# A change to a kernel

A Trainium2 kernel in Tile for eight cores. Each change is traced through the code before it is run; then its result is given, and at the end why.

## The inputs

From the reference program:

~~~python
kernel_name = 'mk_flamingo_gated_d1_seqx_r2_539c44'
~~~

The reference program's inputs, by name, type and shape, before any split over the cores:

~~~text
x: bfloat16 [16, 256, 2048]
ctx_4096: bfloat16 [16, 256, 2048]
g_xattn: bfloat16 [1]
g_ffn: bfloat16 [1]
L0_xattn_Wq: bfloat16 [256, 256]
L0_xattn_bq: bfloat16 [256]
L0_xattn_Wk: bfloat16 [256, 256]
L0_xattn_bk: bfloat16 [256]
L0_xattn_Wv: bfloat16 [256, 256]
L0_xattn_bv: bfloat16 [256]
L0_xattn_Wo: bfloat16 [256, 256]
L0_xattn_bo: bfloat16 [256]
L0_ffn_router_weight: bfloat16 [64, 2048]
L0_ffn_router_bias: bfloat16 [64]
L0_ffn_expert_bias: bfloat16 [64, 2048]
~~~

## The kernel

This version passes the check below.

~~~python
from concourse import mybir
import concourse.bass as bass
import concourse.tile as tile
from concourse.libnrt import logical_to_physical_core_id
from concourse.masks import make_identity
from concourse.replica_groups import CoreAddress, get_dma_mask_from_physical
BF = mybir.dt.bfloat16
F32 = mybir.dt.float32
ENG = mybir.EngineType
ALU = mybir.AluOpType
ACT = mybir.ActivationFunctionType
C, T, E, NB = 256, 2048, 64, 2
HD = 32
QW, KW = 49, 64
NW = 42
NP = NW // 2
GRP = ((0, 4), (4, 4), (8, 4), (12, 3), (15, 3), (18, 3))
PADK = QW * (NW - 1) + KW
PADQ = QW * NW
EPS = 1e-5
DOWN = 2.0 ** -27
def input_shard_spec():
    b = (("core_a", "core_b", "hbm"), None, None)
    return {"x": b, "ctx_4096": b}
def route(arm):
    n4 = int(arm) // 128
    base = arm.logical - arm.logical % 8
    p0 = logical_to_physical_core_id(base, n4)
    t = CoreAddress.from_physical(p0)
    return t.pnc, t.rid, get_dma_mask_from_physical(int(arm) % 128, p0)
def kernel(tc, ins, outs):
    nc = tc.nc
    out = outs[0]
    x_d, c_d = ins["x"], ins["ctx_4096"]
    wd = {k: ins["L0_xattn_W" + k] for k in "qkvo"}
    bd = {k: ins["L0_xattn_b" + k] for k in "qkvo"}
    const = tc.alloc_tile_pool(name="const", bufs=1)
    work = tc.alloc_tile_pool(name="work", bufs=1)
    psum = tc.alloc_tile_pool(name="psum", bufs=1, space=bass.MemoryType.PSUM)
    def g_bank(shape, dt=F32):
        return psum.tile(shape, dt, name="g", bufs=6)
    land = [[const.tile([128, T], BF, name=f"land{s}_{r}")[:] if s >= 2 else nc.dram_tensor(f"land{s}_{r}", (128, T), BF, kind="Internal")[:, :]
             for r in range(1, 8)] for s in range(2 * NB)]
    ident = const.tile([128, 128], BF, name="ident")
    make_identity(nc, ident[:])
    xs, cs = [], []
    for b in range(NB):
        xs.append(const.tile([128, 2, T], BF, name=f"x{b}"))
        cs.append(const.tile([128, 2, PADK], BF, name=f"ctx{b}"))
    wraw = {}
    for k in "kvqo":
        wraw[k] = const.tile([128, 2, C], BF, name="wraw" + k)
    def load_w(eng, k):
        eng.dma_start(out=wraw[k][:], in_=wd[k][:, :].rearrange("(t p) c -> p t c", p=128))
    def load(dst, src, b, off, h):
        nc.sync.dma_start(out=dst[b][:, h, off:off + T], in_=src[b, h * 128:(h + 1) * 128, :])
    warm = const.tile([1, 1], F32, name="warm")
    nc.vector.memset(warm[:], 0.0)
    def load_half(dst, src, b, off, c):
        sl = slice(c * 1024, (c + 1) * 1024)
        nc.sync.dma_start(out=dst[b][:, :, off + c * 1024:off + (c + 1) * 1024], in_=src[b, :, sl].rearrange("(t p) c -> p t c", p=128))
    brow = {k: const.tile([2, 128], BF, name="brow" + k) for k in "qkvo"}
    for k in "kqvo":
        (nc.scalar if k == "k" else nc.gpsimd).dma_start(out=brow[k][:], in_=bd[k][:].rearrange("(t p) -> t p", p=128))
    load_w(nc.scalar, "k")
    load_half(cs, c_d, 0, 8, 0)
    load_half(cs, c_d, 0, 8, 1)
    load_w(nc.scalar, "q")
    load(xs, x_d, 0, 0, 0)
    load(xs, x_d, 0, 0, 1)
    load_w(nc.sync, "v")
    nc.scalar.activation(warm[:], warm[:], ACT.Exp)
    rw = const.tile([E, T], BF, name="rw")
    eb = const.tile([E + 1, T], BF, name="eb")
    for h in range(2):
        load(cs, c_d, 1, 8, h)
    load_w(nc.sync, "o")
    nc.sync.dma_start(out=rw[:], in_=ins["L0_ffn_router_weight"][:, :])
    for h in range(2):
        load(xs, x_d, 1, 0, h)
    nc.sync.dma_start(out=eb[0:E, :], in_=ins["L0_ffn_expert_bias"][:, :])
    bvr = const.tile([1, C], BF, name="bvr")
    nc.gpsimd.dma_start(out=bvr[:], in_=bd["v"][:].unsqueeze(0))
    gg = const.tile([128, 2], BF, name="gg")
    nc.gpsimd.dma_start(out=gg[:, 0:1], in_=ins["g_xattn"][:].partition_broadcast(128))
    nc.gpsimd.dma_start(out=gg[:, 1:2], in_=ins["g_ffn"][:].partition_broadcast(128))
    rbb = const.tile([128, E], BF, name="rbb")
    nc.gpsimd.dma_start(out=rbb[:], in_=ins["L0_ffn_router_bias"][:].partition_broadcast(128))
    for ct in cs:
        nc.vector.memset(ct[:, :, 0:8], 0.0)
        nc.vector.memset(ct[:, :, 8 + T:PADK], 0.0)
    band = const.tile([128, QW], BF, name="band")
    nc.gpsimd.memset(band[:], 1.0)
    for g in range(2):
        sl = band[g * KW:(g + 1) * KW, :]
        nc.gpsimd.affine_select(out=sl, in_=sl, pattern=[[-1, QW]], base=0, channel_multiplier=1, compare_op=ALU.is_ge, fill=0.0)
        nc.gpsimd.affine_select(out=sl, in_=sl, pattern=[[1, QW]], base=15, channel_multiplier=-1, compare_op=ALU.is_ge, fill=0.0)
    sel = const.tile([128, 9, 32], BF, name="sel")
    nc.vector.memset(sel[:], 0.0)
    nc.vector.memset(sel[:].rearrange("p a b -> p (a b)")[:, 0:8 * 33:33], DOWN)
    nc.vector.memset(sel[:, 8, 0:1], DOWN)
    nc.vector.memset(sel[:, 8, 8:32], DOWN)
    nc.vector.memset(sel[:, 0, 6:32], DOWN)
    rsel = const.tile([128, 8, 4, 32], BF, name="rsel")
    nc.gpsimd.memset(rsel[:], 0.0)
    nc.gpsimd.affine_select(out=rsel[:], in_=rsel[:], pattern=[[-1, 8], [-32, 4], [0, 32]], base=0, channel_multiplier=1, compare_op=ALU.not_equal, fill=1.0)
    onef = const.tile([128, 128], BF, name="onef")
    nc.vector.memset(onef[:], 1.0)
    mhalf = const.tile([128, 2], F32, name="mhalf")
    nc.vector.memset(mhalf[:], -0.5)
    padi = const.tile([1, 2, KW], BF, name="padi")
    nc.vector.memset(padi[:], 0.0)
    nc.vector.memset(padi[:, 0, 0:8], 1.0)
    nc.vector.memset(padi[:, 1, 8 + T - QW * (NW - 1):KW], 1.0)
    consts = []
    wT = {}
    def transpose_w(k):
        ps = g_bank([128, 2, C], BF)
        for ot in range(2):
            for ct in range(2):
                nc.tensor.transpose(ps[:, ct, ot * 128:(ot + 1) * 128], wraw[k][:, ot, ct * 128:(ct + 1) * 128], ident[:])
        return ps
    def weight(k):
        ps = transpose_w(k)
        wT[k] = const.tile([128, 2, C], BF, name="wT" + k)
        nc.scalar.copy(wT[k][:], ps[:])
    bcol = const.tile([128, 4, 2], BF, name="bcol")
    bias = const.tile([128, 4, 2], F32, name="bias")
    def bias_columns(ks):
        ps = g_bank([128, 4, 2], BF)
        for i, k in enumerate("qkvo"):
            if k in ks:
                nc.tensor.transpose(ps[:, i, :], brow[k][:], ident[0:2, 0:2])
                nc.scalar.copy(bcol[:, i, :], ps[:, i, :])
                nc.scalar.copy(bias[:, i, :], ps[:, i, :])
    nbv = const.tile([1, C], BF, name="nbv")
    nc.vector.tensor_scalar(out=nbv[:], in0=bvr[:], scalar1=-1.0, scalar2=None, op0=ALU.mult)
    tg = const.tile([128, 2], F32, name="tg")
    nc.scalar.activation(tg[:], gg[:], ACT.Tanh)
    tgd = const.tile([128, 1], F32, name="tgd")
    nc.vector.tensor_scalar(out=tgd[:], in0=tg[:, 0:1], scalar1=DOWN, scalar2=None, op0=ALU.mult)
    def late_consts():
        nc.vector.memset(eb[E:E + 1, :], 1.0)
        ps = transpose_w("o")
        wT["o"] = const.tile([128, 2, C], BF, name="wTo")
        nc.vector.tensor_scalar(out=wT["o"][:], in0=ps[:], scalar1=tgd[:], scalar2=None, op0=ALU.mult)
        yield "c"
        ps = g_bank([128, 2])
        for ot in range(2):
            for ct in range(2):
                nc.tensor.matmul(ps[:, ot:ot + 1], lhsT=wT["o"][:, ct, ot * 128:(ot + 1) * 128], rhs=bcol[:, 2, ct:ct + 1], start=ct == 0, stop=ct == 1)
        bo2 = const.tile([128, 2], F32, name="bo2")
        nc.vector.tensor_scalar(out=bo2[:], in0=ps[:], scalar1=1.0 / DOWN, scalar2=None, op0=ALU.mult)
        nc.vector.scalar_tensor_tensor(out=bo2[:], in0=bias[:, 3, :], scalar=tg[:, 0:1], in1=bo2[:], op0=ALU.mult, op1=ALU.add)
        yield "c"
        wrT = const.tile([128, 16, E], BF, name="wrT")
        ps = g_bank([128, 16, E], BF)
        for j in range(16):
            nc.tensor.transpose(ps[:, j, :], rw[:, j * 128:(j + 1) * 128], ident[0:E, 0:E])
        nc.vector.tensor_copy(wrT[:], ps[:])
        yield "c"
        yield "c"
        sumw = const.tile([128, E], F32, name="sumw")
        ps = g_bank([128, E])
        for j in range(16):
            nc.tensor.matmul(ps[:], lhsT=onef[:], rhs=wrT[:, j, :], start=j == 0, stop=j == 15)
        nc.vector.tensor_copy(sumw[:], ps[:])
        consts.extend((bo2, wrT, sumw))
        yield "c"
    def stats(src, ct, mv):
        st = work.tile([128, 4, 6], F32, name="st", bufs=2)
        for j in range(4):
            nc.vector.bn_stats(out=st[:, j, :], in_=src[:, ct, j * 512:(j + 1) * 512])
        nc.vector.bn_aggr(out=mv[:, ct, :], in_=st[:])
    def rstd_of(mv):
        r = work.tile([128, 2], F32, name="rstd", bufs=4)
        nc.vector.tensor_scalar(out=r[:], in0=mv[:, :, 1], scalar1=EPS, scalar2=None, op0=ALU.add)
        nc.gpsimd.tensor_tensor(out=r[:], in0=r[:], in1=mhalf[:], op=ALU.pow)
        return r
    kps = [const.tile([128, 2, PADK], BF, name=f"kp{b}") for b in range(NB)]
    vps = [const.tile([128, NP, C], BF, name=f"vp{b}") for b in range(NB)]
    qps = [const.tile([128, 2, PADQ], BF, name=f"qp{b}") for b in range(NB)]
    def proj(b):
        ct_, x_, kp, vp, qp = cs[b], xs[b], kps[b], vps[b], qps[b]
        nc.gpsimd.memset(kp[:, :, 0:8], 0.0)
        nc.gpsimd.memset(kp[:, :, 8 + T:PADK], 0.0)
        nc.gpsimd.memset(qp[:, :, T:PADQ], 0.0)
        for j in range(4):
            for ot in range(2):
                ps = g_bank([128, 512])
                for ct in range(2):
                    nc.tensor.matmul(ps[:], lhsT=wT["k"][:, ct, ot * 128:(ot + 1) * 128], rhs=ct_[:, ct, 8 + j * 512:8 + (j + 1) * 512], start=ct == 0, stop=ct == 1)
                nc.scalar.activation(kp[:, ot, 8 + j * 512:8 + (j + 1) * 512], ps[:], ACT.Identity, bias=bias[:, 1, ot:ot + 1])
                yield "k"
        mv = work.tile([128, 2, 2], F32, name="mv1", bufs=2)
        for ct in range(2):
            stats(x_, ct, mv)
        r = rstd_of(mv)
        wqs = work.tile([128, 2, C], BF, name="wqs", bufs=2)
        mhl = work.tile([128, 2, 2], BF, name="mhl", bufs=2)
        for ct in range(2):
            nc.vector.tensor_scalar(out=wqs[:, ct, :], in0=wT["q"][:, ct, :], scalar1=r[:, ct:ct + 1], scalar2=None, op0=ALU.mult)
        nc.vector.tensor_copy(mhl[:, :, 0], mv[:, :, 0])
        nc.vector.tensor_tensor(out=mhl[:, :, 1], in0=mv[:, :, 0], in1=mhl[:, :, 0], op=ALU.subtract)
        qb = work.tile([128, 2], F32, name="qb", bufs=2)
        ps = g_bank([128, 2, 2])
        for ot in range(2):
            for ct in range(2):
                nc.tensor.matmul(ps[:, ot, :], lhsT=wqs[:, ct, ot * 128:(ot + 1) * 128], rhs=mhl[:, ct, :], start=ct == 0, stop=ct == 1)
        nc.vector.tensor_tensor(out=qb[:], in0=bias[:, 0, :], in1=ps[:, :, 0], op=ALU.subtract)
        nc.vector.tensor_tensor(out=qb[:], in0=qb[:], in1=ps[:, :, 1], op=ALU.subtract)
        def q_chunk(j):
            for ot in range(2):
                ps = g_bank([128, 512])
                for ct in range(2):
                    nc.tensor.matmul(ps[:], lhsT=wqs[:, ct, ot * 128:(ot + 1) * 128], rhs=x_[:, ct, j * 512:(j + 1) * 512], start=ct == 0, stop=ct == 1)
                nc.scalar.activation(qp[:, ot, j * 512:(j + 1) * 512], ps[:], ACT.Identity, bias=qb[:, ot:ot + 1])
                yield (b, "q", j, ot)
        yield from q_chunk(0)
        for i0 in range(0, NP, 2):
            n = min(2, NP - i0)
            ps = g_bank([128, 2, C])
            for i in range(n):
                p = i0 + i
                pad = {0: 0, NP - 1: 1}.get(p)
                for ct in range(2):
                    for g in range(2):
                        t0 = (2 * p + g) * QW
                        nc.tensor.matmul(ps[g * KW:(g + 1) * KW, i, :], lhsT=ct_[:, ct, t0:t0 + KW], rhs=wT["v"][:, ct, :], start=ct == 0, stop=ct == 1 and (pad is None or pad != g),
                                         tile_position=(0, g * KW))
                if pad is not None:
                    nc.tensor.matmul(ps[pad * KW:(pad + 1) * KW, i, :], lhsT=padi[:, pad, :], rhs=nbv[:], start=False, stop=True, tile_position=(0, pad * KW))
            (nc.vector.tensor_copy if i0 % 4 else nc.scalar.copy)(vp[:, i0:i0 + n, :], ps[:, 0:n, :])
            yield (b, "v", i0)
        for j in range(1, 4):
            yield from q_chunk(j)
    def scores(b, k):
        kp, qp = kps[b], qps[b]
        p0, n_ = GRP[k]
        n = n_ * QW
        S = [g_bank([128, 512]) for r in range(4)]
        for hh in range(2):
            for i in range(n_):
                for r in range(4):
                    for g in range(2):
                        w = 2 * (p0 + i) + g
                        nc.tensor.matmul(S[r][g * KW:(g + 1) * KW, hh * n + i * QW:hh * n + (i + 1) * QW], lhsT=kp[r * HD:(r + 1) * HD, hh, w * QW:w * QW + KW],
                                         rhs=qp[r * HD:(r + 1) * HD, hh, w * QW:(w + 1) * QW], start=True, stop=True, tile_position=(r * HD, g * KW))
        P = []
        for r in range(4):
            p = work.tile([128, 2 * n], BF, name="p", bufs=8)
            nc.scalar.activation(p[:], S[r][:, 0:2 * n], ACT.Exp, scale=HD ** -0.5)
            pv = p[:].rearrange("p (w q) -> p w q", q=QW)
            nc.gpsimd.tensor_tensor(out=pv, in0=pv, in1=band[:].unsqueeze(1).to_broadcast([128, 2 * n_, QW]), op=ALU.mult)
            P.append(p)
        return P
    def mix(b, k, P):
        vp, qp = vps[b], qps[b]
        p0, n_ = GRP[k]
        n = n_ * QW
        o = psum.tile([128, 1024], F32, name="o", bufs=1)
        d = o[:, 448:576].rearrange("p (g q) -> p g q", g=2)[:, :, 0:QW]
        for i in range(n_):
            for hh in range(2):
                for r in range(4):
                    h = 4 * hh + r
                    for g in range(2):
                        nc.tensor.matmul(o[r * HD:(r + 1) * HD, g * 576 + hh * n + i * QW:g * 576 + hh * n + (i + 1) * QW], lhsT=vp[g * KW:(g + 1) * KW, p0 + i, h * HD:(h + 1) * HD],
                                         rhs=P[r][g * KW:(g + 1) * KW, hh * n + i * QW:hh * n + (i + 1) * QW], start=True, stop=True, tile_position=(g * KW, r * HD))
        for m in range(2 * n_):
            for r in range(4):
                for g in range(2):
                    nc.tensor.matmul(d[r * HD:(r + 1) * HD, g, :], lhsT=sel[g * KW:(g + 1) * KW, 8 if m == 0 and n_ == 4 else m, :],
                                     rhs=P[r][g * KW:(g + 1) * KW, m * QW:(m + 1) * QW], start=m == 0, stop=m == 2 * n_ - 1, tile_position=(g * KW, r * HD))
        rec = work.tile([128, 2, QW], BF, name="rec", bufs=2)
        with nc.allow_low_precision(reason="the reciprocal is a bf16 matmul operand"):
            nc.vector.reciprocal(rec[:], d)
        t0, t1 = 2 * p0 * QW, 2 * (p0 + n_) * QW
        for g in range(2):
            dst = qp[:, :, t0:t1].rearrange("p h (i g q) -> p h g i q", g=2, q=QW)[:, :, g]
            nc.scalar.copy(dst, o[:, g * 576:g * 576 + 2 * n].rearrange("p (h i q) -> p h i q", h=2, q=QW))
        return rec
    def normalise(b, k, rec):
        qp = qps[b]
        p0, n_ = GRP[k]
        t0, t1 = 2 * p0 * QW, 2 * (p0 + n_) * QW
        for hh in range(2):
            rp = g_bank([128, 512])
            for i in range(n_):
                nc.tensor.matmul(rp[:, i * 2 * QW:(i + 1) * 2 * QW], lhsT=rsel[:, hh * n_ + i].rearrange("p r c -> p (r c)"), rhs=rec[:].rearrange("p g q -> p (g q)"), start=True, stop=True)
            nc.vector.tensor_tensor(out=qp[:, hh, t0:t1], in0=qp[:, hh, t0:t1], in1=rp[:, 0:t1 - t0], op=ALU.mult)
    x2Ts = [None] * NB
    mv2 = [const.tile([128, 2, 2], F32, name=f"mv2_{b}") for b in range(NB)]
    def residual(b):
        x_, ao = xs[b], qps[b]
        x2T = x2Ts[b] = work.tile([128, 16, C], BF, name="x2T", bufs=2)
        st = work.tile([128, 2, 4, 6], F32, name="st2", bufs=2)
        def flip(j):
            ps = g_bank([128, 4, C], BF)
            for i in range(4):
                for ot in range(2):
                    nc.tensor.transpose(ps[:, i, ot * 128:(ot + 1) * 128], x_[:, ot, (4 * j + i) * 128:(4 * j + i + 1) * 128], ident[:])
            nc.scalar.copy(x2T[:, 4 * j:4 * j + 4, :], ps[:])
        for j in range(4):
            for ot in range(2):
                ps = g_bank([128, 512])
                for ct in range(2):
                    nc.tensor.matmul(ps[:], lhsT=wT["o"][:, ct, ot * 128:(ot + 1) * 128], rhs=ao[:, ct, j * 512:(j + 1) * 512], start=ct == 0, stop=False)
                nc.tensor.matmul(ps[:], lhsT=ident[:], rhs=x_[:, ot, j * 512:(j + 1) * 512], start=False, stop=True)
                nc.scalar.activation(x_[:, ot, j * 512:(j + 1) * 512], ps[:], ACT.Identity, bias=bo2[:, ot:ot + 1])
                nc.vector.bn_stats(out=st[:, ot, j, :], in_=x_[:, ot, j * 512:(j + 1) * 512])
                yield (b, "o", j, ot)
            if j:
                flip(j - 1)
                yield (b, "t", j)
        yield "gap"
        flip(3)
        for ot in range(2):
            nc.vector.bn_aggr(out=mv2[b][:, ot, :], in_=st[:, ot])
    def route_out(b):
        x_, x2T, mv = xs[b], x2Ts[b], mv2[b]
        r = rstd_of(mv)
        nm = work.tile([128, 2], F32, name="nm", bufs=2)
        nc.vector.tensor_scalar(out=nm[:], in0=mv[:, :, 0], scalar1=-1.0, scalar2=None, op0=ALU.mult)
        held = []
        for ot in range(2):
            ps = g_bank([128, E])
            for j in range(16):
                nc.tensor.matmul(ps[:], lhsT=x2T[:, j, ot * 128:(ot + 1) * 128], rhs=wrT[:, j, :], start=j == 0, stop=j == 15)
            l = work.tile([128, E], F32, name="l", bufs=2)
            nc.vector.scalar_tensor_tensor(out=l[:], in0=sumw[:], scalar=nm[:, ot:ot + 1], in1=ps[:], op0=ALU.mult, op1=ALU.add)
            nc.vector.scalar_tensor_tensor(out=l[:], in0=l[:], scalar=r[:, ot:ot + 1], in1=rbb[:], op0=ALU.mult, op1=ALU.add)
            m8 = work.tile([128, 8], F32, name="m8", bufs=2)
            nc.vector.max(m8[:], l[:])
            nmx = work.tile([128, 1], F32, name="nmx", bufs=2)
            nc.vector.tensor_scalar(out=nmx[:], in0=m8[:, 0:1], scalar1=-1.0, scalar2=None, op0=ALU.mult)
            e = work.tile([128, E], F32, name="e", bufs=2)
            se = work.tile([128, 1], F32, name="se", bufs=2)
            nc.scalar.activation(e[:], l[:], ACT.Exp, bias=nmx[:], accum_out=se[:])
            lr = work.tile([128, E], F32, name="lr", bufs=2)
            nc.vector.match_replace(out=lr[:], in_to_replace=m8[:], in_values=l[:], imm_value=-3e38)
            sw = work.tile([128, 1], F32, name="sw", bufs=2)
            nc.vector.scalar_tensor_tensor(out=e[:], in0=lr[:], scalar=-2e38, in1=e[:], op0=ALU.is_le, op1=ALU.mult, accum_out=sw[:])
            cc_ = work.tile([128, 4], F32, name="cc_", bufs=2)
            nc.vector.reciprocal(cc_[:, 0:1], se[:])
            nc.vector.tensor_tensor(out=cc_[:, 0:1], in0=cc_[:, 0:1], in1=tg[:, 1:2], op=ALU.mult)
            wdn = work.tile([128, E + 1], BF, name="wdn", bufs=2)
            nc.vector.tensor_scalar(out=wdn[:, 0:E], in0=e[:], scalar1=cc_[:, 0:1], scalar2=None, op0=ALU.mult)
            nc.vector.tensor_scalar(out=cc_[:, 1:2], in0=sw[:], scalar1=cc_[:, 0:1], scalar2=r[:, ot:ot + 1], op0=ALU.mult, op1=ALU.mult)
            nc.vector.tensor_scalar(out=cc_[:, 2:3], in0=cc_[:, 1:2], scalar1=1.0, scalar2=None, op0=ALU.add)
            nc.vector.tensor_tensor(out=wdn[:, E:E + 1], in0=cc_[:, 1:2], in1=nm[:, ot:ot + 1], op=ALU.mult)
            held.append((cc_, wdn))
            yield (b, "l", ot)
        yield "gap"
        yield "gap"
        for ot in range(2):
            cc_, wdn = held[ot]
            ps = g_bank([E + 1, 128], BF)
            nc.tensor.transpose(ps[:], wdn[:], ident[:])
            wdT = work.tile([E + 1, 128], BF, name="wdT", bufs=2)
            nc.vector.tensor_copy(wdT[:], ps[:])
            yield (b, "w", ot)
            for j in range(4):
                ps = g_bank([128, 512])
                nc.tensor.matmul(ps[:], lhsT=wdT[:], rhs=eb[:, j * 512:(j + 1) * 512], start=True, stop=True)
                sl = x_[:, ot, j * 512:(j + 1) * 512]
                nc.vector.scalar_tensor_tensor(out=sl, in0=sl, scalar=cc_[:, 2:3], in1=ps[:], op0=ALU.mult, op1=ALU.add)
                yield (b, "e", ot, j)
            deliver(b, ot)
    with tc.collective(replica_groups=[list(range(8))], shared_outs=[l for ls in land for l in ls], sems=2 * NB * 7) as cc:
        def deliver(b, h):
            s = 2 * b + h
            for arm in tc.SwitchCoreId([ENG.Pool, ENG.SP], n=256):
                rank = arm.logical % 8
                if rank == 0:
                    if s == 0:
                        cc.wait_entry_barrier(synchronizes=[])
                    nc.sync.dma_start(out=out[b, h * 128:(h + 1) * 128, :], in_=xs[b][:, h, :])
                    for r in range(1, 8):
                        cc.wait_inc(cc.sems[s * 7 + r - 1], 16 if r < 4 else 8, acquire=[land[s][r - 1]])
                        nc.sync.dma_start(out=out[2 * r + b, h * 128:(h + 1) * 128, :], in_=land[s][r - 1])
                else:
                    pid, rid, mask = route(arm)
                    cc.remote_dma(land[s][rank - 1], xs[b][:, h, :], remote_sem=cc.sems[s * 7 + rank - 1], pid=pid, routing_id=rid, dma_engine_mask=mask)
        done = set()
        def interleave(gens, other, start, every):
            n = 0
            for g in gens:
                for step in g:
                    yield step
                    n += 1
                    if n >= start and n % every == 0 and other is not None:
                        if next(other, None) is None:
                            other = None
            if other is not None:
                yield from other
        def pull(gens, n=1, until=None):
            while gens and (n > 0 or (until is not None and until not in done)):
                try:
                    done.add(next(gens[0]))
                    n -= 1
                except StopIteration:
                    gens.pop(0)
        def attention(b, fill, per, after):
            prev = None
            for k in range(len(GRP) + 1):
                P = None
                if k < len(GRP):
                    need = (b, "q", min(3, (2 * sum(GRP[k]) * QW - 1) // 512), 1)
                    if need not in done:
                        pull(fill, 0, need)
                    P = scores(b, k)
                    pull(fill, per[0])
                if prev is not None:
                    need = (b, "v", (sum(GRP[k - 1]) - 1) // 2 * 2)
                    if need not in done:
                        pull(fill, 0, need)
                    rec = mix(b, k - 1, prev)
                    pull(fill, per[1])
                    normalise(b, k - 1, rec)
                    after(k - 1)
                    pull(fill, per[2])
                prev = P
        with tc.manual_schedule(engines={ENG.PE}):
            weight("k")
            bias_columns("k")
            fill = [proj(0)]
            pull(fill, 7)
            weight("q")
            bias_columns("qvo")
            pull(fill, 1)
            weight("v")
            pull(fill, 0, (0, "q", 0, 1))
            fill += [proj(1)]
            fill = [interleave(fill, late_consts(), 20, 4)]
            attention(0, fill, (3, 2, 2), lambda k: None)
            pull(fill, 100)
            bo2, wrT, sumw = consts
            fill = [residual(0), route_out(0)]
            res1 = [residual(1)]
            attention(1, fill, (2, 2, 2), lambda k: pull(res1, {1: 2, 2: 3, 4: 3}.get(k, 0)))
            pull(fill, 100)
            pull(res1, 100)
            pull([route_out(1)], 100)
    psum.release()
    work.release()
    const.release()
~~~

## The check

Each version is built for the chip and then run in the instruction-level simulator with its race detector on. The run must end, and the outputs must be finite and agree with the reference within bounds. A version can fail by a data race, a semaphore race, a deadlock, NaN or inf, wrong values, a read of memory that it has not written, or a refusal by the build. The simulator fills memory that was never written with NaN and refuses most reads of bytes that still belong to an earlier tile. Tile gives a tile its slot at its first write; tiles of one tag take their slots in the order in which the code first writes them, while other ready work may be reordered; a deadlock over slots is found when the kernel is built.

## Change 1, to the kernel above

~~~diff
--- before.py
+++ after.py
@@ -17,11 +17,11 @@
 GRP = ((0, 4), (4, 4), (8, 4), (12, 3), (15, 3), (18, 3))
 PADK = QW * (NW - 1) + KW
 PADQ = QW * NW
+PADF = T + 15
 EPS = 1e-5
 DOWN = 2.0 ** -27
 def input_shard_spec():
-    b = (("core_a", "core_b", "hbm"), None, None)
-    return {"x": b, "ctx_4096": b}
+    return {}
 def route(arm):
     n4 = int(arm) // 128
     base = arm.logical - arm.logical % 8
@@ -39,26 +39,29 @@
     psum = tc.alloc_tile_pool(name="psum", bufs=1, space=bass.MemoryType.PSUM)
     def g_bank(shape, dt=F32):
         return psum.tile(shape, dt, name="g", bufs=6)
-    land = [[const.tile([128, T], BF, name=f"land{s}_{r}")[:] if s >= 2 else nc.dram_tensor(f"land{s}_{r}", (128, T), BF, kind="Internal")[:, :]
+    land = [[const.tile([128, T + 2], BF, name=f"land{s}_{r}")[:] if s >= 2 else nc.dram_tensor(f"land{s}_{r}", (128, T), BF, kind="Internal")[:, :]
              for r in range(1, 8)] for s in range(2 * NB)]
+    for l in land[-1]:
+        nc.vector.memset(l[:, T:T + 2], 0.0)
     ident = const.tile([128, 128], BF, name="ident")
     make_identity(nc, ident[:])
     xs, cs = [], []
     for b in range(NB):
-        xs.append(const.tile([128, 2, T], BF, name=f"x{b}"))
+        xs.append(const.tile([128, 2, T + 2], BF, name=f"x{b}"))
         cs.append(const.tile([128, 2, PADK], BF, name=f"ctx{b}"))
     wraw = {}
     for k in "kvqo":
         wraw[k] = const.tile([128, 2, C], BF, name="wraw" + k)
     def load_w(eng, k):
         eng.dma_start(out=wraw[k][:], in_=wd[k][:, :].rearrange("(t p) c -> p t c", p=128))
+    pid = nc.sync.partition_id()
     def load(dst, src, b, off, h):
-        nc.sync.dma_start(out=dst[b][:, h, off:off + T], in_=src[b, h * 128:(h + 1) * 128, :])
+        nc.sync.dma_start(out=dst[b][:, h, off:off + T], in_=src[bass.ds(pid * NB + b, 1), h * 128:(h + 1) * 128, :].rearrange("o p t -> (o p) t"))
     warm = const.tile([1, 1], F32, name="warm")
     nc.vector.memset(warm[:], 0.0)
     def load_half(dst, src, b, off, c):
         sl = slice(c * 1024, (c + 1) * 1024)
-        nc.sync.dma_start(out=dst[b][:, :, off + c * 1024:off + (c + 1) * 1024], in_=src[b, :, sl].rearrange("(t p) c -> p t c", p=128))
+        nc.sync.dma_start(out=dst[b][:, :, off + c * 1024:off + (c + 1) * 1024], in_=src[bass.ds(pid * NB + b, 1), :, sl].rearrange("o (t p) c -> p (o t) c", p=128))
     brow = {k: const.tile([2, 128], BF, name="brow" + k) for k in "qkvo"}
     for k in "kqvo":
         (nc.scalar if k == "k" else nc.gpsimd).dma_start(out=brow[k][:], in_=bd[k][:].rearrange("(t p) -> t p", p=128))
@@ -177,7 +180,7 @@
         nc.vector.tensor_scalar(out=r[:], in0=mv[:, :, 1], scalar1=EPS, scalar2=None, op0=ALU.add)
         nc.gpsimd.tensor_tensor(out=r[:], in0=r[:], in1=mhalf[:], op=ALU.pow)
         return r
-    kps = [const.tile([128, 2, PADK], BF, name=f"kp{b}") for b in range(NB)]
+    kps = [const.tile([128, 2, PADK + 1], BF, name=f"kp{b}") for b in range(NB)]
     vps = [const.tile([128, NP, C], BF, name=f"vp{b}") for b in range(NB)]
     qps = [const.tile([128, 2, PADQ], BF, name=f"qp{b}") for b in range(NB)]
     def proj(b):
@@ -291,7 +294,7 @@
             nc.vector.tensor_tensor(out=qp[:, hh, t0:t1], in0=qp[:, hh, t0:t1], in1=rp[:, 0:t1 - t0], op=ALU.mult)
     x2Ts = [None] * NB
     mv2 = [const.tile([128, 2, 2], F32, name=f"mv2_{b}") for b in range(NB)]
-    def residual(b):
+    def residual(b, bo_):
         x_, ao = xs[b], qps[b]
         x2T = x2Ts[b] = work.tile([128, 16, C], BF, name="x2T", bufs=2)
         st = work.tile([128, 2, 4, 6], F32, name="st2", bufs=2)
@@ -307,7 +310,7 @@
                 for ct in range(2):
                     nc.tensor.matmul(ps[:], lhsT=wT["o"][:, ct, ot * 128:(ot + 1) * 128], rhs=ao[:, ct, j * 512:(j + 1) * 512], start=ct == 0, stop=False)
                 nc.tensor.matmul(ps[:], lhsT=ident[:], rhs=x_[:, ot, j * 512:(j + 1) * 512], start=False, stop=True)
-                nc.scalar.activation(x_[:, ot, j * 512:(j + 1) * 512], ps[:], ACT.Identity, bias=bo2[:, ot:ot + 1])
+                nc.scalar.activation(x_[:, ot, j * 512:(j + 1) * 512], ps[:], ACT.Identity, bias=bo_[:, ot:ot + 1])
                 nc.vector.bn_stats(out=st[:, ot, j, :], in_=x_[:, ot, j * 512:(j + 1) * 512])
                 yield (b, "o", j, ot)
             if j:
@@ -317,8 +320,13 @@
         flip(3)
         for ot in range(2):
             nc.vector.bn_aggr(out=mv2[b][:, ot, :], in_=st[:, ot])
-    def route_out(b):
+    def route_out(b, deliver):
         x_, x2T, mv = xs[b], x2Ts[b], mv2[b]
+        if b == NB - 1:
+            fsum = work.tile([128, 2], F32, name="fsum", bufs=1)
+            nc.vector.tensor_tensor(out=fsum[:], in0=mv2[0][:, :, 0], in1=mv2[1][:, :, 0], op=ALU.add)
+            nc.vector.tensor_scalar(out=x_[:, 1, T:T + 1], in0=fsum[:, 0:1], scalar1=fsum[:, 1:2], scalar2=0.0, op0=ALU.add, op1=ALU.mult)
+            nc.vector.tensor_copy(x_[:, 1, T + 1:T + 2], x_[:, 1, T:T + 1])
         r = rstd_of(mv)
         nm = work.tile([128, 2], F32, name="nm", bufs=2)
         nc.vector.tensor_scalar(out=nm[:], in0=mv[:, :, 0], scalar1=-1.0, scalar2=None, op0=ALU.mult)
@@ -366,7 +374,8 @@
                 sl = x_[:, ot, j * 512:(j + 1) * 512]
                 nc.vector.scalar_tensor_tensor(out=sl, in0=sl, scalar=cc_[:, 2:3], in1=ps[:], op0=ALU.mult, op1=ALU.add)
                 yield (b, "e", ot, j)
-            deliver(b, ot)
+            if deliver is not None:
+                deliver(b, ot)
     with tc.collective(replica_groups=[list(range(8))], shared_outs=[l for ls in land for l in ls], sems=2 * NB * 7) as cc:
         def deliver(b, h):
             s = 2 * b + h
@@ -375,13 +384,13 @@
                 if rank == 0:
                     if s == 0:
                         cc.wait_entry_barrier(synchronizes=[])
-                    nc.sync.dma_start(out=out[b, h * 128:(h + 1) * 128, :], in_=xs[b][:, h, :])
+                    nc.sync.dma_start(out=out[b, h * 128:(h + 1) * 128, :], in_=xs[b][:, h, 0:T])
                     for r in range(1, 8):
                         cc.wait_inc(cc.sems[s * 7 + r - 1], 16 if r < 4 else 8, acquire=[land[s][r - 1]])
-                        nc.sync.dma_start(out=out[2 * r + b, h * 128:(h + 1) * 128, :], in_=land[s][r - 1])
+                        nc.sync.dma_start(out=out[2 * r + b, h * 128:(h + 1) * 128, :], in_=land[s][r - 1][:, 0:T])
                 else:
                     pid, rid, mask = route(arm)
-                    cc.remote_dma(land[s][rank - 1], xs[b][:, h, :], remote_sem=cc.sems[s * 7 + rank - 1], pid=pid, routing_id=rid, dma_engine_mask=mask)
+                    cc.remote_dma(land[s][rank - 1], xs[b][:, h, 0:land[s][0].shape[-1]], remote_sem=cc.sems[s * 7 + rank - 1], pid=pid, routing_id=rid, dma_engine_mask=mask)
         done = set()
         def interleave(gens, other, start, every):
             n = 0
@@ -436,12 +445,115 @@
             attention(0, fill, (3, 2, 2), lambda k: None)
             pull(fill, 100)
             bo2, wrT, sumw = consts
-            fill = [residual(0), route_out(0)]
-            res1 = [residual(1)]
+            fill = [residual(0, bo2), route_out(0, deliver)]
+            res1 = [residual(1, bo2)]
             attention(1, fill, (2, 2, 2), lambda k: pull(res1, {1: 2, 2: 3, 4: 3}.get(k, 0)))
             pull(fill, 100)
             pull(res1, 100)
-            pull([route_out(1)], 100)
+            pull([route_out(1, deliver)], 100)
+    flags = const.tile([128, 8], F32, name="flags")
+    nc.vector.tensor_copy(flags[:, 0:1], xs[-1][:, 1, T:T + 1])
+    for r in range(1, 8):
+        nc.vector.tensor_copy(flags[:, r:r + 1], land[-1][r - 1][:, T:T + 1])
+    fine = const.tile([128, 8], BF, name="fine")
+    nc.vector.tensor_scalar(out=fine[:], in0=flags[:], scalar1=0.0, scalar2=None, op0=ALU.is_equal)
+    ps = g_bank([1, 8])
+    nc.tensor.matmul(ps[:], lhsT=onef[:, 0:1], rhs=fine[:], start=True, stop=True)
+    nfine = const.tile([1, 1], F32, name="nfine")
+    nc.vector.reduce_sum(out=nfine[:], in_=ps[:], axis=mybir.AxisListType.X)
+    bad = const.tile([1, 1], mybir.dt.int32, name="bad")
+    nc.vector.tensor_scalar(out=bad[:], in0=nfine[:], scalar1=-1.0, scalar2=8.0 * 128, op0=ALU.mult, op1=ALU.add)
+    nbad = nc.values_load(bad[0:1, 0:1], min_val=0, max_val=8 * 128)
+    def f32(t, n):
+        a = t[:]
+        if len(a.shape) == 3:
+            a = a.rearrange("p a b -> p (a b)")
+        return a[:, 0:2 * n].bitcast(F32)
+    def safe_batch(i):
+        X, CT, AO = xs[0], cs[0], qps[0]
+        KF, QF, VF = f32(vps[0], PADF), f32(vps[1], PADF), f32(kps[0], PADF)
+        tmp = [f32(l, 512) for l in land[2][0:6]]
+        prod, mx, e, den, num, sc = tmp
+        for h in range(2):
+            nc.sync.dma_start(out=X[:, h, 0:T], in_=x_d[bass.ds(i, 1), h * 128:(h + 1) * 128, :].rearrange("o p t -> (o p) t"))
+            nc.sync.dma_start(out=CT[:, h, 8:8 + T], in_=c_d[bass.ds(i, 1), h * 128:(h + 1) * 128, :].rearrange("o p t -> (o p) t"))
+        mv = work.tile([128, 2, 2], F32, name="mv1", bufs=2)
+        for ct in range(2):
+            stats(X, ct, mv)
+        r = rstd_of(mv)
+        wq = f32(kps[1], 512).rearrange("p (t c) -> p t c", t=2)
+        whl = work.tile([128, 2, 2, C], BF, name="whl", bufs=1)
+        mhl = work.tile([128, 2, 2], BF, name="mhl", bufs=2)
+        for ct in range(2):
+            nc.vector.tensor_scalar(out=wq[:, ct, :], in0=wT["q"][:, ct, :], scalar1=r[:, ct:ct + 1], scalar2=None, op0=ALU.mult)
+        nc.vector.tensor_copy(whl[:, 0], wq)
+        nc.vector.tensor_tensor(out=whl[:, 1], in0=wq, in1=whl[:, 0], op=ALU.subtract)
+        nc.vector.tensor_copy(mhl[:, :, 0], mv[:, :, 0])
+        nc.vector.tensor_tensor(out=mhl[:, :, 1], in0=mv[:, :, 0], in1=mhl[:, :, 0], op=ALU.subtract)
+        for ot in range(2):
+            o_ = slice(ot * 128, (ot + 1) * 128)
+            ps = g_bank([128, 2])
+            for ct in range(2):
+                for z in range(2):
+                    nc.tensor.matmul(ps[:], lhsT=whl[:, z, ct, o_], rhs=mhl[:, ct, :], start=ct + z == 0, stop=ct + z == 2)
+            qb = work.tile([128, 2], F32, name="qb", bufs=2)
+            nc.vector.tensor_tensor(out=qb[:, 0:1], in0=bias[:, 0, ot:ot + 1], in1=ps[:, 0:1], op=ALU.subtract)
+            nc.vector.tensor_tensor(out=qb[:, 0:1], in0=qb[:, 0:1], in1=ps[:, 1:2], op=ALU.subtract)
+            for buf in (KF, VF):
+                nc.vector.memset(buf[:, 0:8], 0.0)
+                nc.vector.memset(buf[:, 8 + T:PADF], 0.0)
+            for j in range(4):
+                t_ = slice(j * 512, (j + 1) * 512)
+                for k, buf, bi in (("k", KF, 1), ("v", VF, 2)):
+                    ps = g_bank([128, 512])
+                    for ct in range(2):
+                        nc.tensor.matmul(ps[:], lhsT=wT[k][:, ct, o_], rhs=CT[:, ct, 8 + j * 512:8 + (j + 1) * 512], start=ct == 0, stop=ct == 1)
+                    nc.scalar.activation(buf[:, 8 + j * 512:8 + (j + 1) * 512], ps[:], ACT.Identity, bias=bias[:, bi, ot:ot + 1])
+                ps = g_bank([128, 512])
+                for ct in range(2):
+                    for z in range(2):
+                        nc.tensor.matmul(ps[:], lhsT=whl[:, z, ct, o_], rhs=X[:, ct, t_], start=ct + z == 0, stop=ct + z == 2)
+                nc.scalar.activation(QF[:, t_], ps[:], ACT.Identity, bias=qb[:, 0:1])
+            def dots(j, w):
+                ps = g_bank([128, 512])
+                nc.vector.tensor_tensor(out=prod, in0=QF[:, j * 512:(j + 1) * 512], in1=KF[:, j * 512 + w:(j + 1) * 512 + w], op=ALU.mult)
+                nc.tensor.matmul(ps[:], lhsT=heads[:], rhs=prod, start=True, stop=True)
+                return ps
+            for j in range(4):
+                for w in range(16):
+                    ps = dots(j, w)
+                    if w == 0:
+                        nc.vector.tensor_copy(mx, ps[:])
+                    else:
+                        nc.vector.tensor_tensor(out=mx, in0=ps[:], in1=mx, op=ALU.max)
+                for w in range(16):
+                    ps = dots(j, w)
+                    nc.vector.tensor_tensor(out=sc, in0=ps[:], in1=mx, op=ALU.subtract)
+                    nc.scalar.activation(e, sc, ACT.Exp, scale=HD ** -0.5)
+                    nc.vector.tensor_tensor(out=sc, in0=e, in1=VF[:, j * 512 + w:(j + 1) * 512 + w], op=ALU.mult)
+                    if w == 0:
+                        nc.vector.tensor_copy(den, e)
+                        nc.vector.tensor_copy(num, sc)
+                    else:
+                        nc.vector.tensor_tensor(out=den, in0=den, in1=e, op=ALU.add)
+                        nc.vector.tensor_tensor(out=num, in0=num, in1=sc, op=ALU.add)
+                nc.vector.reciprocal(den, den)
+                nc.vector.scalar_tensor_tensor(out=AO[:, ot, j * 512:(j + 1) * 512], in0=num, scalar=1.0 / DOWN, in1=den, op0=ALU.mult, op1=ALU.mult)
+        for step in residual(0, boS):
+            pass
+        for step in route_out(0, None):
+            pass
+        for h in range(2):
+            nc.sync.dma_start(out=out[bass.ds(i, 1), h * 128:(h + 1) * 128, :].rearrange("o p t -> (o p) t"), in_=X[:, h, 0:T])
+    with tc.If(nbad > 0):
+        heads = const.tile([128, 128], F32, name="heads")
+        nc.vector.memset(heads[:], 0.0)
+        for r in range(4):
+            nc.vector.memset(heads[r * HD:(r + 1) * HD, r * HD:(r + 1) * HD], 1.0)
+        boS = const.tile([128, 2], F32, name="boS")
+        nc.vector.tensor_scalar(out=boS[:], in0=bias[:, 3, :], scalar1=tg[:, 0:1], scalar2=None, op0=ALU.mult)
+        with tc.For_i(0, 16) as i:
+            safe_batch(i)
     psum.release()
     work.release()
     const.release()
~~~

### Trace

1. The hunks in order.
   - `PADF = T + 15` = 2063. `input_shard_spec` returns `{}`, so each core holds all 16 batches.
   - `land` tiles for s >= 2 become [128, 2050], and `land[-1]` gets columns 2048:2050 memset. `xs` becomes [128, 2, 2050].
   - `pid = nc.sync.partition_id()`; `load` and `load_half` index `pid * NB + b`.
   - `kps` gains one column. `residual` takes `bo_`, `route_out` takes `deliver`, and b == 1 writes `x_[:, 1, T:T + 2]`.
   - `deliver` slices outputs to T and sends `0:land[s][0].shape[-1]`.
   - New tail: `flags`, `fine`, a count in PSUM tag "g", `nfine`, `bad`, `values_load`, then an `If` holding `For_i` and `safe_batch`.

2. Input indexing. Core r reads batches 2r and 2r+1; the largest index is 7*2+1 = 15 of 16. "o p t -> (o p) t" merges a size-1 dim, giving [128, 2048] against `dst[b][:, h, off:off + T]`. "o (t p) c -> p (o t) c" gives [128, 2, 1024], equal to the destination. Rank 0 stores remote results at `out[2 * r + b`, the same numbering. All these DMAs are on SP, where the register lives. Indexing is consistent if the partition id equals the logical rank; the code for `partition_id` is not printed.

3. SBUF space, rounded to 32 B.
   - Const: land 14*4128 = 57792, xs 16448, ctx 16640, kps 16640, vps 21504, qps 16512, wraw and wT 8192, rw and eb 8192, rsel and wrT 4096. The small tiles, with `heads` 512 included, come to about 4.9 KB. Sum near 171 KB (about 170900 B).
   - Work: x2T 16384, p 6400, wqs 2048, whl 2048, the rest about 4.1 KB, near 31000 B.
   - The total is about 202000 B against about 208 KiB, more than 10 KB spare. Space closes.

4. Views in `f32`. `vps[0]` flattens to 5376 bf16, and 4126 are needed. `kps[0]` flattens to 2*2074 = 4148, and 4126 are needed. `land[2][0..5]` have 2050, and 1024 are needed. The largest KF slice is j=3, w=15: 1551:2063, the end of the buffer. Row sizes are even in bf16, so each bitcast row starts on 4 bytes. All in bounds.

5. Operands of the fallback.
   - `dots` multiplies fp32 `heads` by fp32 `prod`, N=512, one bank.
   - `tensor_tensor(out=mx, in0=ps[:], in1=mx)` has one PSUM input, as does the `sc` subtraction.
   - The `whl` groups run (ct,z) = (0,0) start, (0,1), (1,0), (1,1) stop. No GpSimd instruction touches PSUM.
   - `heads` and `boS` are made before `For_i`. `AO` gets 1/DOWN and `wT["o"]` carries DOWN; `boS` is the output bias alone, since V already has its bias. The arithmetic holds.

6. Slots in the fallback. `x2T` has 2 slots, and each trip makes one. `dots` tiles are consumed before the next but five. `held` keeps `cc_` and `wdn` at two each with bufs=2. No cycle over slots appears.

7. Count for healthy data. `fsum` is finite, and (a+b)*0.0 is 0 or -0, both equal to 0. `fine` is 1 in 128*8 cells. The matmul gives 128 in each of 8 columns, `reduce_sum` gives 1024, and `-1024 + 1024 = 0`. So `nbad > 0` is false and the body is skipped. Every cell in `flags` must be written: column 0 comes from `x_[:, 1, T:T + 1]`, the others from `land[-1][..][:, T:T+1]`, memset on every core and overwritten on rank 0 by the peers. Closed.

8. `route_out(1)` order. `mv2[0]` is written by `residual(0)`, drained by `pull(fill, 100)`. `mv2[1]` is written at the end of `residual(1)`, drained by `pull(res1, 100)`. Both precede `fsum`. The pointer scalar and the immediate are legal together.

9. Does the start memset of `land[-1]` race the peers' writes? Rank 0's DVE writes bytes that rank r later writes remotely. The order must come from the collective's entry, through `shared_outs`. `wait_entry_barrier(synchronizes=[])` sits only in rank 0's arm, and the ready signal's dependencies are not printed. This stays open as a lesser risk; a ready signal that follows prior accesses of its shared outputs would close it. The later DVE reads of rank 0's landings follow `acquire=[land[s][r - 1]]`.

10. What does each delivery read? `cc.remote_dma(land[s][rank - 1], xs[b][:, h, 0:land[s][0].shape[-1]], ...)`.
    - s=0, 1: the DRAM landing is 2048 wide; `xs[0][:, h, 0:2048]`, all loaded.
    - s=3: 2050 wide, `xs[1][:, 1, 0:2050]`. Columns 2048 and 2049 are written by the `tensor_scalar` and by `tensor_copy(x_[:, 1, T + 1:T + 2], ...)`. Closed.
    - s=2: `land[2]` also satisfies `s >= 2`, so its shape is 2050. The source is `xs[1][:, 0, 0:2050]`.

    Who writes `xs[1][:, 0, 2048:2050]`? `load(xs, x_d, 1, 0, h)` writes `off:off + T` = 0:2048. `residual` writes j*512 slices up to 2048. The `route_out` multiply-add ends at 2048. The flag writes name index 1 in the middle dim, bytes 4100+4096 onward; the unwritten ones are bytes 4096:4100 of each partition. No memset covers `xs`.

11. Is that read real on some core? Ranks 1 to 7 take the `else` arm at `deliver(1, 0)`, so seven cores read 4 never-written bytes per partition on every schedule. They hold NaN fill and would be copied into `land[2][r-1][:, 2048:2050]` on rank 0. The output DMA takes `[:, 0:T]`, and the fallback's `tmp` uses only 1024 columns, so no value reaches the output. The fault is in the read itself. The change fills column T+1 on h=1 although `flags` reads only column T, which fits a transfer whose whole source must be written.

12. Rest of the transfer: 2050 columns into 2050, and semaphore amounts `16 if r < 4 else 8` unchanged with the same mask. Nothing else is found there.

13. Weighing. The certain finding is the s=2 delivery, reading `xs[1][:, 0, 2048:2050]`, which nothing writes. It comes before the flag code and on all schedules. It could instead surface as a NaN on the way, or pass unnoticed if a plain copy goes unchecked, since the values are discarded. The memset against the remote write is only possible. The forecast is a refused read of unwritten memory.

Verdict before the run: it reads memory that it has not written, or goes out of bounds (chance of passing: 33 in 100).

### Result

The version read memory that it had not written, or went out of bounds.

~~~text
concourse.bass_interp.WorkerFailure: Worker process crashed during simulation: 4 (exit code 1)
Worker 4 raised RuntimeError: Attempt to read data for sbuf tensor x1_131 (id: 23) accessed memory that's partially uninitialized
~~~

## Trying a fix

Steps 10 and 11 found this fault: worker 4 reads `x1_131` in delivery s=2, and bytes 4096:4100 of each partition, `xs[1][:, 0, 2048:2050]`, have no writer. A repair can write them before the send. One memset does so and keeps the 2050-column transfer matched to its landing.

~~~diff
--- before.py
+++ after.py
@@ -50,4 +50,5 @@
         xs.append(const.tile([128, 2, T + 2], BF, name=f"x{b}"))
         cs.append(const.tile([128, 2, PADK], BF, name=f"ctx{b}"))
+    nc.vector.memset(xs[-1][:, 0, T:T + 2], 0.0)
     wraw = {}
     for k in "kvqo":
~~~

The memset writes the last two columns of half 0 on every core, so the s=2 source is complete; half 1 already gets its two columns from the flag code, and batch 0 sends only 2048. No space is added and no slot is touched. What the early stop may have hidden is the start memset of `land[-1]` against the peers' writes, the runtime count, or a refusal concerning the fallback. These risks are moderate. Chance of passing: 72 in 100.

The patched version passed the check.

The run confirms that the added memset ends the refused read; the patched version was not run on a chip. It cures the fault by writing the source, gives up no part of the change, and still sends two spare columns. A 2048-wide `land[2]` is another place to mend. The forecast's "a refusal concerning the fallback" could not be a build refusal, since simulation had begun. With `nbad` zero, as step 7 derives, the fallback's arithmetic stays untested.

## Why change 1 failed

The deciding rule is the check's: a `cc.remote_dma` whose SBUF source covers memory that was never written is refused, even where the values are later discarded. Before the change each send of `xs[b][:, h, :]` covered exactly the 2048 columns that `load` had filled.

On a chip (not run) the code shows no harm from the stray values, which the output slice and `tmp` leave out. Only the checker objects.

The trace in hindsight. Step 10 decided it, by taking the delivery slot by slot and listing every writer of the source. Step 11 holds too: it places the read on the sending ranks.

Step 2 rested on the unprinted `partition_id`, and step 9 on the unprinted ready signal. The patched version keeps the batch indexing and the memset of `land[-1]`, and it passed, so neither fails the check; for a chip, step 9 stays not run. Step 3's conclusion that the tiles fit in SBUF also holds: the failing build reached simulation.

To carry over. When tiles are widened to carry extra columns and a transfer takes its width from the destination's shape, list for each slot who writes the extra source columns. Here only one of the two halves of `xs[1]` had a writer for them.
